# A change to a kernel

A Trainium2 kernel in raw Bass. Each change is traced through the code before it is run; then its result is given, and at the end why.

## The inputs

From the reference program:

~~~python
kernel_name = 'mk_prb_d1_jaxref_r8_7a434a'
_drawn_inputs = setup_inputs
def setup_inputs(seed: int=0):
    np.random.seed(seed)
    _w = jnp.asarray
    def _L0_attn_setup():
        import jax, jax.numpy as jnp
        import numpy as np
        B, N, D = (8, 128, 512)
        H = 8
        HEAD_DIM = D // H
        E = HEAD_DIM // H
        key = jax.random.key(seed)
        ks = jax.random.split(key, 7)
        s = 0.02
        return {'x': jax.random.normal(ks[0], (B, N, D), dtype=jnp.float32), 'Wqk_w': jax.random.normal(ks[1], (2 * HEAD_DIM, D), dtype=jnp.float32) * s, 'Wqk_b': jnp.zeros((2 * HEAD_DIM,), dtype=jnp.float32), 'Wv_w': jax.random.normal(ks[2], (HEAD_DIM, D), dtype=jnp.float32) * s, 'Wv_b': jnp.zeros((HEAD_DIM,), dtype=jnp.float32), 'Wo_w': jax.random.normal(ks[3], (D, HEAD_DIM), dtype=jnp.float32) * s, 'Wo_b': jnp.zeros((D,), dtype=jnp.float32)}
    _L0_attn_in = _L0_attn_setup()
    def _L0_ffn_setup():
        import jax, jax.numpy as jnp
        import numpy as np
        TOP_K = 2
        key = jax.random.key(seed)
        k0, k1, k2 = jax.random.split(key, 3)
        B, S, D, H, E = (4, 256, 512, 512, 8)
        sc = 1.0 / np.sqrt(D).astype(np.float32)
        x = jax.random.normal(k0, (B, S, D), dtype=jnp.float32)
        W_gate = jax.random.normal(k1, (D, E), dtype=jnp.float32) * sc
        b_gate = jnp.zeros((E,), dtype=jnp.float32)
        W_e = jax.random.normal(k2, (E, D, H), dtype=jnp.float32) * sc
        b_e = jnp.zeros((E, H), dtype=jnp.float32)
        return {'x': x, 'W_gate': W_gate, 'b_gate': b_gate, 'W_e': W_e, 'b_e': b_e}
    _L0_ffn_in = _L0_ffn_setup()
    _d = {'L0_attn_x': _L0_attn_in['x'], 'L0_attn_Wqk_w': _L0_attn_in['Wqk_w'], 'L0_attn_Wqk_b': _L0_attn_in['Wqk_b'], 'L0_attn_Wv_w': _L0_attn_in['Wv_w'], 'L0_attn_Wv_b': _L0_attn_in['Wv_b'], 'L0_attn_Wo_w': _L0_attn_in['Wo_w'], 'L0_attn_Wo_b': _L0_attn_in['Wo_b'], 'L0_ffn_W_gate': _L0_ffn_in['W_gate'], 'L0_ffn_b_gate': _L0_ffn_in['b_gate'], 'L0_ffn_W_e': _L0_ffn_in['W_e'], 'L0_ffn_b_e': _L0_ffn_in['b_e']}
    _x0 = _d['L0_attn_x']
    _d['L0_attn_x'] = jax.random.normal(jax.random.fold_in(jax.random.key(seed), 1), (4, 512, 512), dtype=_x0.dtype)
    del _x0
    return _d
def setup_inputs(seed=0):
    import zlib
    import numpy as np
    out = dict(_drawn_inputs(seed))
    spreads = {'L0_attn_Wqk_b': (0.0, 0.8),
     'L0_attn_Wv_b': (0.0, 0.8),
     'L0_attn_Wo_b': (0.0, 0.1),
     'L0_ffn_b_gate': (0.0, 0.1),
     'L0_ffn_b_e': (0.0, 0.1)}
    factors = {'L0_attn_Wqk_w': 8.0, 'L0_attn_Wv_w': 8.0, 'L0_attn_Wo_w': 8.0}
    for name, (base, spread) in spreads.items():
        noise = np.random.default_rng([zlib.crc32(name.encode()), seed]).standard_normal(out[name].shape)
        drawn = base * np.exp(spread * noise) if base else spread * noise
        out[name] = jnp.asarray(drawn.astype(out[name].dtype))
    for name, factor in factors.items():
        out[name] = (out[name] * factor).astype(out[name].dtype)
    return out
~~~

## The kernel

This version passes the check below. Parts that the changes do not touch are left out, as marked.

~~~python
from contextlib import ExitStack
import concourse.bass as bass
from concourse import mybir
F32 = mybir.dt.float32
F32R = mybir.dt.float32r
BF16 = mybir.dt.bfloat16
F16 = mybir.dt.float16
I32 = mybir.dt.int32
U32 = mybir.dt.uint32
ALU = mybir.AluOpType
ACT = mybir.ActivationFunctionType
AX = mybir.AxisListType
P = 128
B, N, D = 4, 512, 512
T = B * N
NT = T // P
KC = D // P
H, HE = 8, 8
HD = H * HE
G = 2
HG = H // G
NE, F = 8, 512
QT = N // P
NS = (2 * T + NE * (P - 1)) // P
NSE = NS + NS % 2
NC = 2 * NT
EPS = 1e-5
BY_128 = 1.5 * 2.0 ** 30
VC = HE + 1
V0 = 2 * HD
GC = V0 + H * VC
PW = GC + NE
RI = 6
RW = 5
RING = 3
GROUPS = ((0, 2), (2, 4), (4, 6), (6, 8), (8, 12), (12, 16))
RX = 14
XF = 12
LATE = 4
NW = 2 * LATE
SCALES_AT = {0: 4, 2: 5}
SPLIT_STEP = dict(zip((5, 7, 9, 11, 13, 15), range(NW - 2)))
W_STEP = {0: 0, 1: 1, 3: 2, 5: 3, 7: 4, 9: 5, 11: 6, 12: 7}
LATE_STEP = {13: (LATE,), 14: (LATE + 1,), 15: (LATE + 2, LATE + 3)}
TOPS_AT = {8: (0,), **{i: (2 * i - 17, 2 * i - 16) for i in range(9, NT)}}
AFTER = NE - 1
K_LAY, Q_LAY = (0, 1, 1, 1), (0, 2, 0, 2)
FREE_0, FREE_1 = NT, 2 * NT
SCORES_AT = 5, 21
FIRST_UNIT_AT = NS - 2
assert SCORES_AT[0] + H * QT // 2 <= SCORES_AT[1] and SCORES_AT[1] + H * QT // 2 <= FIRST_UNIT_AT
FIRST_HALF, HALVES = 2, 48
BY_ROWS = [(b, g) for b in range(B - 1) for g in range(G)]
def attention_and_experts(nc, x, wqk, bqk, wv, bv, wo, bo, wg, bg, we, be, out):
    x_rows = x.rearrange("b n d -> (b n) d")
    out_rows = out.rearrange("b n d -> (b n) d")
    xn_dram = nc.dram_tensor("xn_rows", (T, D), F32).ap()
    y_dram = nc.dram_tensor("expert_rows", (NS * P, F), F32).ap()
    ctx = ExitStack()
    with ctx:
        def sb(name, shape, dt, where=ctx):
            return where.enter_context(nc.sbuf_tensor(name, shape, dt))
        def sem(name):
            return ctx.enter_context(nc.semaphore(name))
        ident = sb("ident", [P, P], F32)
        ones = sb("ones", [P, P], BF16)
        const_era = ExitStack()
        before = sb("before", [P, P], BF16, const_era)
# ... lines 69 to 94 left out
        row_in = sb("row_in", [P, RI, D], F32, rows_era)
# ... lines 96 to 111 left out
        t_hi = sb("t_hi", [P, 2, D], F32R, turned_era)
        t_lo = sb("t_lo", [P, 2, D], F32R, turned_era)
# ... lines 114 to 153 left out
        ps_l = ctx.enter_context(nc.psum_tensor("ps_l", [P, 4, 512], F32))
        ps_r = ctx.enter_context(nc.psum_tensor("ps_r", [P, RING, 512], F32))
        ps_o = ctx.enter_context(nc.psum_tensor("ps_o", [P, 512], F32))
        ps_y, ps_t = ps_l[:, 0:2, :], ps_l[:, 2:4, :]
# ... lines 158 to 185 left out
        w_in = [sem(f"w_in{s}") for s in range(RW)]
        late_in = [sem(f"late_in{s}") for s in range(NE - LATE)]
        w_hi_made = sem("w_hi_made")
        w_lo_made = sem("w_lo_made")
        bias_e_in = [sem(f"bias_e_in{k}") for k in range(2)]
        mask_ready = sem("mask_ready")
        ramp_ready = sem("ramp_ready")
        counted = sem("counted")
        experts_known = sem("experts_known")
        hot_ready = sem("hot_ready")
        pairs_ready = sem("pairs_ready")
        values_hot = sem("values_hot")
        tokens_found = sem("tokens_found")
        gather_ready = sem("gather_ready")
        rows_in = [sem(f"rows_in{s}") for s in range(RI)]
        rows_turned = sem("rows_turned")
        rows_hi = sem("rows_hi")
        rows_lo = sem("rows_lo")
        y_made = sem("y_made")
        y_biased = sem("y_biased")
        y_done = sem("y_done")
        y_out = [sem(f"y_out{s}") for s in range(4)]
        k_laid = [sem(f"k_laid{b}") for b in range(B)]
        q_laid = [sem(f"q_laid{b}") for b in range(B)]
        misc_filled = sem("misc_filled")
        freed_by_act = sem("freed_by_act")
        freed_by_dve = sem("freed_by_dve")
        scores_ready = sem("scores_ready")
        max_laid = sem("max_laid")
        max_moved = sem("max_moved")
        logits_ready = sem("logits_ready")
        exp_done = sem("exp_done")
        pv_done = sem("pv_done")
        values_wide = sem("values_wide")
        o_kept = sem("o_kept")
        o_laid = sem("o_laid")
        acc_in = [sem(f"acc_in{i}") for i in range(NT)]
# ... lines 223 to 228 left out
        def first_values(b):
            return v_first[:, b - 1] if b else v_first_0[:]
        def second_values(b):
            return v_second[:, QT * (b - 1):QT * b] if b else v_second_0[:]
        def unit_jobs(b, u):
            plan = {(0, 2): [("max", 1, 1)], (0, 3): [("k", 3, 0)], (0, 4): [("k", 3, 1)], (0, 5): [("q", 3, 0)], (0, 7): [("q", 3, 1)],
                    (1, 0): [("max", 2, 0)], (2, 0): [("max", 2, 1)], (2, 5): [("max", 3, 0)], (3, 2): [("max", 3, 1)]}.get((b, u), [])
            if b == B - 1:
                return plan + {2: [("o", b - 1, 0)], 3: [("turn", b - 1, 0)], 4: [("out", b - 1, 0), ("out", b - 1, 1)],
                               5: [("out", b - 1, 2)], 6: [("out", b - 1, 3), ("o", b, 0)]}.get(u, [])
            last = {2: [("o", b - 1, 0)], 3: [("turn", b - 1, 0)], 4: [("out", b - 1, 0)], 5: [("out", b - 1, 1)],
                    6: [("out", b - 1, 2)], 7: [("out", b - 1, 3)]}.get(u, [])
            return plan + (last if b >= 1 else [])
        def tile_jobs(n):
            return {14: [("max", 0, 0)], 18: [("k", 1, 0), ("k", 1, 1)],
                    20: [("q", 1, 0), ("q", 1, 1)], 22: [("max", 0, 1)], 30: [("max", 1, 0)], 32: [("k", 2, 0), ("k", 2, 1)],
                    34: [("q", 2, 0), ("q", 2, 1)], FIRST_UNIT_AT: [("first", 0, j) for j in range(HG)]}.get(n, [])
        def batch_scores(b, first, count):
            return [("score", b, HG * (a // (HG * QT)) + a % HG, a // HG % QT) for a in range(first, first + count)]
        def tile_scores(n):
            for b in range(2):
                k = n - SCORES_AT[b]
                if 0 <= k < H * QT // 2 and k % 2 == 0:
                    return batch_scores(b, 2 * k, HG)
            return []
        def tile_maxima(n):
            for b in range(2):
                k = n - SCORES_AT[b]
                if 0 <= k < H * QT // 2:
                    return batch_scores(b, 2 * k, 2)
            return []
        def spread_scores():
            halves = [[] for t in range(2 * 2 * HG * B)]
            left = [("score", b, g * HG + j, i) for b in range(2, B) for g in range(G) for i in range(QT) for j in range(HG)]
            for k in range(HALVES):
                t = FIRST_HALF + k
                for n in range(2 * H * QT * k // HALVES, 2 * H * QT * (k + 1) // HALVES):
                    taken = [item[2] % HG for item in halves[t]] + [2 * (t % 2), 2 * (t % 2) + 1]
                    item = [item for item in left if item[2] % HG not in taken][0]
                    left.remove(item)
                    halves[t].append(item)
            return halves
        half_scores = spread_scores()
        TAIL = ("o", 0), ("o", 1), ("turn", 0), ("out", 0), ("turn", 1), ("out", 1), ("out", 2), ("out", 3)
        LAST = 2 * HG * B - 1
        query_halves = [slice(N // 2 * part, N // 2 * (part + 1)) for part in range(2)]
        ring = [("k", 0, 0), ("k", 0, 1), ("q", 0, 0), ("q", 0, 1)]
        for n in range(NS):
            ring += tile_scores(n) + tile_jobs(n)
        for b in range(B):
            for u in range(2 * HG):
                t = 2 * (2 * HG * b + u)
                ring += half_scores[t] + unit_jobs(b, u) + half_scores[t + 1]
        in_tiles = 4 + sum(len(tile_scores(n) + tile_jobs(n)) for n in range(NS))
        last_jobs = [job for u in range(HG, 2 * HG) for job in unit_jobs(B - 1, u)]
        in_bank = {item: n % (RING + 1) if n < in_tiles else (n - in_tiles) % RING for n, item in enumerate(ring)}
        in_bank |= {job: n % (RING - 1) for n, job in enumerate(last_jobs)}
        user_before = {item: [other for other in ring[:n] if in_bank[other] == in_bank[item]][-1:] for n, item in enumerate(ring)}
        KEPT = ("k", "q", "max", "turn", "first")
        score_no = {item: n for n, item in enumerate(item for item in ring if item[0] == "score")}
        misc_no = {item: n for n, item in enumerate(item for item in ring if item[0] != "score")}
        act_no = {item: n for n, item in enumerate(item for item in ring if item[0] in KEPT)}
        dve_no = {item: n for n, item in enumerate(item for item in ring if item[0] not in KEPT)}
        group_scores = {(b, g): [item for item in ring if item[0] == "score" and item[1] == b and item[2] // HG == g] for b in range(B) for g in range(G)}
        def ring_bank(item):
            return ps_r[:, in_bank[item], :] if in_bank[item] < RING else ps_o[:]
        def wait_kept(eng, item):
            if item[0] in KEPT:
                eng.wait_ge(freed_by_act, act_no[item] + 1)
            else:
                eng.wait_ge(freed_by_dve, dve_no[item] + 1)
        def wait_bank(eng, item):
            for other in user_before[item]:
                wait_kept(eng, other)
        def wait_moved(eng, b, g):
            eng.wait_ge(max_moved, 16 * 2 * QT * (G * b + g + 1))
        def wait_filled(eng, job):
            eng.wait_ge(misc_filled, misc_no[job] + 1)
        def wait_tail(eng, kind, part):
            eng.wait_ge(misc_filled, len(misc_no) + TAIL.index((kind, part)) + 1)
        def logit_pair(half):
            return (ps_t, ps_y)[half]
        def last_sums(part):
            return (ps_o[:], ps_r[:, RING - 1, :])[part]
        def tail_bank(i):
            return (ps_l[:, 2, :], ps_r[:, 2, :], ps_o[:], ps_l[:, 3, :])[i]
        def v_columns(ap):
            return ap[:, :, V0:GC].rearrange("p c (h e) -> p c h e", e=VC)
        ramp_ps, lower_ps = ps_t[:, 0, 0:NSE], ps_t[:, 0, NE * NE:2 * NE * NE].rearrange("p (e f) -> p e f", e=NE)
        pairs_ps, tokens_ps = ps_t[:, 0, P:2 * P], ps_t[:, 0, 3 * P + 2 * NC:3 * P + 3 * NC]
        ramp_pairs = pairs_ps.bitcast(F16).rearrange("p (c k) -> p c k", k=2)
        token_pairs = tokens_ps[:, 0:NC // 2].bitcast(F16).rearrange("p (j k) -> p j k", k=2)
        place = ps_t[:, 0, 2 * P:2 * P + NT * NE].rearrange("p (i e) -> p i e", e=NE)
        slot_f = ps_t[:, 0, 3 * P:3 * P + NC].rearrange("p (r i) -> p r i", r=2)
        assert NSE <= NE * NE and 2 * NE * NE <= P and NT * NE <= P and T <= 2 ** 11 and (NT - 2) % 2 == 0
        slot_t = ps_t[:, 0, 3 * P + NC:3 * P + 2 * NC].rearrange("p (r i) -> p r i", r=2)
        wp_ps = ps_r[:, 0:2, :].rearrange("p a (c n) -> p (a c) n", c=2)[:, :, 0:3 * HD]
        def x_buf(i):
            at = i % RX
            if at < RI:
                return row_in[:, at, :]
            return w_split[:, NE - 1, (at - RI) // KC, (at - RI) % KC, :].bitcast(F32)
        def x_landed(eng, i):
            eng.wait_ge(x_in[i % RX], 16 * (i // RX + 1))
        gate_ps = ps_y[:, 0, 0:KC * NE]
        gate_t = gate_ps.rearrange("p (e c) -> p c e", c=KC)
        wo_ps = ps_t[:, 1, :].rearrange("k (c p) -> k c p", c=KC)
        bias_ps = ps_y[:, 1, 0:PW]
        gate_raw = w_split[0:KC, NE - 2, 1, 0:2, :].bitcast(F32).rearrange("c a n -> c (a n)")
        bias_row = w_split[0:1, NE - 2, 1, 2, 0:PW].bitcast(F32)
        one_row = w_split[0:1, NE - 2, 1, 3, 0:P].bitcast(F32)
        def by_columns(w):
            return w[:].rearrange("k (p c) -> k c p", c=KC)
        def weight_buf(n):
            return w_split[:, NE - 2, 0, n, :].bitcast(F32)
        def norm_group(i):
            return [first <= i < end for first, end in GROUPS].index(True)
        def lay_out(eng, step, steps, b, which):
            s, first, hi_at, lo_at, laid = ((0, 0.0, (2, 10), 18, q_laid[b]) if which == "q" else
                                            (1, 1.0, (2, 18), 10, k_laid[b]))
            exact = proj[:, QT * b:QT * (b + 1), 0:2 * HD].rearrange("p i (h e s) -> p i h e s", e=HE, s=2)[:, :, :, :, s]
            heads = lay[(Q_LAY if which == "q" else K_LAY)[b]][:].rearrange("p i (h c) -> p i h c", c=32)
            for at in hi_at:
                eng.tensor_copy(heads[:, :, :, at:at + HE].bitcast(F32R), exact).then_inc(step, 1)
            eng.memset(heads[:, :, :, 0:2], first).then_inc(step, 1)
            steps[0] += 3
            eng.wait_ge(step, steps[0])
            eng.tensor_tensor(heads[:, :, :, lo_at:lo_at + HE], exact, heads[:, :, :, hi_at[0]:hi_at[0] + HE],
                              ALU.subtract).then_inc(laid, 1)
        block = ctx.enter_context(nc.Block())
        @block.sync
        def _(sp):
            def load_x(i):
                if i >= RX:
                    sp.wait_ge(xn_made, i - RX + 1)
                sp.dma_start(x_buf(i), x_rows[i * P:(i + 1) * P, :]).then_inc(x_in[i % RX], 16)
            def load_w(c):
                if c >= RW:
                    sp.wait_ge(w_hi_made, c - RW + 1)
                e, half = divmod(c, 2)
                src = we[e].rearrange("(c p) h -> p c h", p=P)[:, 2 * half:2 * half + 2, :]
                sp.dma_start(w_split[:, e, 1, 2 * half:2 * half + 2, :].bitcast(F32), src).then_inc(w_in[c % RW], 16)
            def load_late(e):
                if e == NE - 1:
                    sp.wait_ge(xn_made, RX)
                sp.dma_start(w_split[:, e, 1, :, :].bitcast(F32), we[e].rearrange("(c p) h -> p c h", p=P)).then_inc(late_in[e - LATE], 16)
# ... lines 375 to 385 left out
            def load_bias_e(k):
                es = slice(NE // 2 * k, NE // 2 * (k + 1))
                sp.dma_start(bias_e[:, es, :], be[es, :].rearrange("(a e) h -> a e h", a=1).to_broadcast([P, NE // 2, F])).then_inc(bias_e_in[k], 16)
            sp.wait_ge(projected, NT)
            sp.wait_ge(proj_kept, NT)
            load_bias_e(0)
            sp.wait_ge(rows_turned, 2)
            load_bias_e(1)
            def move_max(b, g):
                if (b, g) != (0, 0):
                    sp.wait_ge(max_moved, 16 * 2 * QT * (G * b + g))
                wait_kept(sp, ("max", b, g))
                for s in range(2):
                    for i in range(QT):
                        rows = slice((s * QT + i) * HG, (s * QT + i + 1) * HG)
                        sp.dma_start(q_t[b][s:P:32, g, i * P:(i + 1) * P].bitcast(F32), max_rows[rows, g, :].bitcast(F32)).then_inc(max_moved, 16)
            MOVES_AT = {15: (0, 0), 23: (0, 1), 31: (1, 0)}
# ... lines 403 to 407 left out
            def load_acc(i):
                sp.dma_start(acc[:, i, :], x_rows[i * P:(i + 1) * P, :]).then_inc(acc_in[i], 16)
            def store(i):
                if i < NT - QT:
                    wait_kept(sp, ("out", i // QT, i % QT))
                elif i < NT - 1:
                    sp.wait_ge(res_made, i - (NT - QT) + 1)
                else:
                    sp.wait_ge(last_made, 1)
                sp.dma_start(out_rows[i * P:(i + 1) * P, :], res[:, i % 4, :]).then_inc(res_out[i % 4], 16)
# ... lines 418 to 431 left out
        def _(pool):
            steps = [0]
            def link(ins):
                steps[0] += 1
                ins.then_inc(pool_step, 1)
                pool.wait_ge(pool_step, steps[0])
# ... lines 438 to 450 left out
            def root(g):
                ts = slice(*GROUPS[g])
                pool.wait_ge(var_ready, g + 1)
                link(pool.tensor_scalar(small[:, 0, ts], mv[:, ts, 1], EPS, None, ALU.add))
                pool.tensor_tensor(small[:, 2, ts], small[:, 0, ts], small[:, 4, ts], ALU.pow).then_inc(root_ready, 1)
            def pool_scales(g):
                ts = slice(*GROUPS[g])
                mean, d, r, a, s = mv[:, ts, 0], small[:, 0, ts], small[:, 2, ts], small[:, 1, ts], small[:, 3, ts]
                pool.wait_ge(var_ready, g + 1)
                link(pool.tensor_scalar(d, mv[:, ts, 1], EPS, None, ALU.add))
                link(pool.tensor_tensor(r, d, small[:, 4, ts], ALU.pow))
                link(pool.tensor_tensor(a, r, d, ALU.mult))
                link(pool.tensor_tensor(d, a, r, ALU.mult))
                link(pool.tensor_scalar(a, d, 0.5, -1.5, ALU.mult, ALU.add))
                link(pool.tensor_tensor(s, a, r, ALU.mult))
                pool.tensor_tensor(small[:, 6, ts], mean, s, ALU.mult).then_inc(norm_ready, 1)
                pool.tensor_scalar(small[:, 5, ts], s, -1.0, None, ALU.mult).then_inc(norm_ready, 1)
            def low_half(c):
                e, half = divmod(c, 2)
                pool.wait_ge(w_in[c % RW], 16 * (c // RW + 1))
                pool.wait_ge(w_hi_made, c + 1)
                cs = slice(2 * half, 2 * half + 2)
                pool.tensor_tensor(w_split[:, e, 1, cs, :], w_split[:, e, 1, cs, :].bitcast(F32), w_split[:, e, 0, cs, :].bitcast(F32),
                                   ALU.subtract).then_inc(w_lo_made, 1)
            for w in (wp_hi, wp_lo):
                pool.memset(v_columns(w[:])[:, :, :, HE].bitcast(F32), 0.0).then_inc(sums_ready, 1)
# ... lines 477 to 484 left out
            pool.tensor_copy(weight_buf(2).rearrange("p (c r k) -> p c r k", c=KC, r=2),
                             weight_buf(3)[:, 0:KC * HD].rearrange("p (c k) -> p c k", c=KC).unsqueeze(2).to_broadcast([P, KC, 2, HD])).then_inc(wo_doubled, 1)
            pool.wait_ge(consts_ready, 6)
            pool.tensor_copy(ramp_2[:], ramp[:].unsqueeze(2).to_broadcast([P, P, 2])).then_inc(pairs_ready, 1)
# ... lines 489 to 505 left out
            def gather(n):
                if n >= RI:
                    pool.wait_ge(rows_turned, n - RI + 1)
                pool.indirect_dma_start(row_in[:, n % RI, :], None, xn_dram,
                                        bass.IndirectOffsetOnAxis(ap=gather_i[:, n:n + 1], axis=0)).then_inc(rows_in[n % RI], 16)
            for n in range(RI):
                if n == 3:
# ... lines 513 to 516 left out
            def widen(b):
                tiles = slice(QT * b, QT * (b + 1))
                heads = proj[:, tiles, V0:GC].rearrange("p i (g j e) -> p i g j e", g=G, e=VC)
                pool.tensor_copy(first_values(b)[:, :, 0:VC], heads[:, 0, 0]).then_inc(values_wide, 1)
                pool.tensor_copy(second_values(b)[:, :, :, VC:2 * VC], heads[:, :, 1]).then_inc(values_wide, 1)
# ... lines 522 to 554 left out
            def add_rows(i, r):
                if r == 0:
                    pool.wait_ge(acc_in[i], 16)
                else:
                    pool.wait_ge(y_added[i], 16)
                pool.indirect_dma_start(acc[:, i, :], None, y_dram,
                                        bass.IndirectOffsetOnAxis(ap=slots_i[:, r, i:i + 1], axis=0),
                                        compute_op=ALU.add).then_inc(y_added[i], 16)
# ... lines 563 to 570 left out
        def _(act):
            def row(ap):
                return ap.rearrange("(a d) -> a d", a=1).to_broadcast([P, ap.shape[0]])
# ... lines 574 to 578 left out
            def one(ap):
                return ap.rearrange("(a d) -> a d", a=1)
            act.dma_start(bias_row[:, 0:2 * HD], one(bqk)).then_inc(biases_in, 16)
            act.dma_start(bias_row[:, V0:GC].rearrange("p (h e) -> p h e", e=VC)[:, :, 0:HE], one(bv).rearrange("a (h e) -> a h e", e=HE)).then_inc(biases_in, 16)
            act.dma_start(bias_row[:, GC:PW], one(bg)).then_inc(biases_in, 16)
            act.dma_start(weight_buf(3)[:, 0:KC * HD], wo.rearrange("(p c) k -> p (c k)", c=KC)).then_inc(wo_in, 16)
            def split_w(c):
                e, half = divmod(c, 2)
                if c < NW:
                    act.wait_ge(w_in[c % RW], 16 * (c // RW + 1))
                else:
                    act.wait_ge(late_in[e - LATE], 16)
                act.activation(w_split[:, e, 0, 2 * half:2 * half + 2, :], w_split[:, e, 1, 2 * half:2 * half + 2, :].bitcast(F32),
                               ACT.Copy).then_inc(w_hi_made, 1)
            def hi(i):
                act.wait_ge(turned, i + 1)
                if i >= 2:
                    act.wait_ge(projected, i - 1)
                act.activation(t_hi[:, i % 2, :], ps_t[:, i % 2, :], ACT.Copy).then_inc(hi_made, 1)
            def projection_halves():
                act.wait_ge(weights_turned, 1)
                act.activation(wp_hi[:, :, 0:V0], wp_ps[:, :, 0:V0], ACT.Copy).then_inc(weights_split, 1)
                act.activation(v_columns(wp_hi[:])[:, :, :, 0:HE], wp_ps[:, :, V0:3 * HD].rearrange("p c (h e) -> p c h e", e=HE),
                               ACT.Copy).then_inc(weights_split, 1)
            for i in range(NT):
                act.wait_ge(norm_ready, 2 * (norm_group(i) + 1))
# ... lines 605 to 612 left out
                if i == 1:
                    act.wait_ge(gate_turned, 1)
                    act.activation(wp_hi[:, :, GC:PW], gate_t, ACT.Copy).then_inc(weights_split, 1)
                if i >= 1:
                    hi(i - 1)
                if i == 1:
                    act.wait_ge(bias_spread, 1)
                    act.activation(bias_p[:], bias_ps, ACT.Copy).then_inc(bias_kept, 1)
                if i == 2:
                    act.dma_start(bias_o[:], row(bo)).then_inc(bias_o_in, 16)
                if i in SPLIT_STEP:
                    split_w(SPLIT_STEP[i])
            hi(NT - 1)
            act.wait_ge(consts_ready, 6)
            act.wait_ge(lo_made, NT - 1)
            act.wait_ge(pairs_ready, 2)
            act.activation(ramp_ps, ramp[:, 0:NSE], ACT.Copy).then_inc(ramp_ready, 1)
            act.activation(pairs_ps, ramp_2[:].rearrange("p c k -> p (c k)").bitcast(F32), ACT.Copy).then_inc(ramp_ready, 1)
            act.activation(tokens_ps[:, 0:NC // 2], token_2[:].rearrange("p r i -> p (r i)").bitcast(F32), ACT.Copy).then_inc(ramp_ready, 1)
            act.activation(lower_ps, lower[:], ACT.Copy).then_inc(ramp_ready, 1)
            for c in range(NW - 2, NW):
                split_w(c)
            act.wait_ge(bias_o_in, 16)
            act.activation(bias_o[:], bias_o[:], ACT.Copy, scale=0.5).then_inc(half_bias, 1)
            act.wait_ge(wo_turned, 1)
            act.activation(by_columns(wo_hi), wo_ps, ACT.Copy).then_inc(wo_split, 1)
            for c in range(NW, NW + 4):
                split_w(c)
            def rows_high(n):
                act.wait_ge(rows_turned, n + 1)
                if n >= 2:
                    act.wait_ge(y_made, n - 1)
                act.activation(t_hi[:, n % 2, :], ps_t[:, n % 2, :], ACT.Copy).then_inc(rows_hi, 1)
            def relu(n):
                act.wait_ge(y_biased, n + 1)
                act.activation(row_mid[:, n % 4, :], row_mid[:, n % 4, :], ACT.Relu, scale=0.5).then_inc(y_relu, 1)
            def keep(kind, b, g):
                job = (kind, b, g)
                wait_filled(act, job)
                if kind == "first":
                    act.wait_ge(y_made, FREE_1)
                    act.activation(probs[:, 0, g, :], ring_bank(job), ACT.Exp).then_inc(freed_by_act, 1)
                    return
                if kind == "k":
                    if b == 2:
                        act.wait_ge(y_made, FREE_1)
                    dst = k_t[b][:, g, :]
                elif kind == "q" or kind == "max" and (b, g) not in BY_ROWS:
                    dst = q_t[b][:, g, :]
                elif kind == "max":
                    if b >= 1:
                        wait_moved(act, b - 1, g)
                    act.activation(max_rows[:, g, :], ring_bank(job)[0:2 * QT * HG, 0:P], ACT.Copy).then_inc(freed_by_act, 1)
                    return
                else:
                    if b >= 1:
                        wait_filled(act, ("out", b - 1, QT - 1))
                    dst = o_t[:]
                act.activation(dst, ring_bank(job), ACT.Copy).then_inc(freed_by_act, 1)
            def exponentials(n, half):
                act.wait_ge(logits_ready, 2 * n + half - 1)
                if n == 1:
                    act.wait_ge(y_made, NS)
                if half == 0 and n >= 2:
                    act.wait_ge(pv_done, n - 1)
                for cs in query_halves if (n, half) == (LAST, 1) else [slice(0, N)]:
                    act.activation(probs[:, n % 2, 2 * half:2 * half + 2, cs], logit_pair(half)[:, :, cs], ACT.Exp).then_inc(exp_done, 1)
# ... lines 680 to 696 left out
            def keep_o(units):
                act.wait_ge(pv_done, units)
                b = (units - 1) // (2 * HG)
                if b >= 1:
                    wait_filled(act, ("o", b - 1, 0))
                act.activation(o_sum[:, 0, :], ps_o[:], ACT.Copy).then_inc(o_kept, 1)
            for b in range(B):
                for u in range(2 * HG):
# ... lines 705 to 714 left out
            for part in range(2):
                act.wait_ge(pv_done, LAST + 1 + part)
                act.activation(o_sum[:, 1, query_halves[part]], last_sums(part)[:, query_halves[part]], ACT.Copy).then_inc(o_kept, 1)
            wait_filled(act, ("out", B - 2, QT - 1))
            for part in range(2):
                wait_tail(act, "turn", part)
                act.activation(o_t[:, query_halves[part]], ps_y[:, part, query_halves[part]], ACT.Copy).then_inc(o_kept, 1)
            act.wait_ge(res_out[(NT - 1) % 4], 16 * ((NT - 1) // 4))
            wait_tail(act, "out", QT - 1)
            act.activation(res[:, (NT - 1) % 4, :], tail_bank(QT - 1), ACT.Copy).then_inc(last_made, 1)
        @block.vector
        def _(dve):
            steps = [0]
            def link(ins):
                steps[0] += 1
                ins.then_inc(dve_step, 1)
                dve.wait_ge(dve_step, steps[0])
            def moments(i):
                x_landed(dve, i)
                link(dve.bn_stats(stats[:, i % 4, :], x_buf(i)))
                dve.bn_aggr(mv[:, i, :], stats[:, i % 4, :]).then_inc(dve_step, 1)
                steps[0] += 1
            def variance(g):
                ts = slice(*GROUPS[g])
                dve.wait_ge(dve_step, steps[0])
                dve.tensor_scalar(ps_o[:, ts], mv[:, ts, 1], EPS, None, ALU.add).then_inc(var_ready, 1)
            ENDS = {end - 1 for first, end in GROUPS[2:]}
            def later_moments(i):
                x_landed(dve, i)
                link(dve.bn_stats(stats[:, i % 4, :], x_buf(i)))
                dve.bn_aggr(mv[:, i, :], stats[:, i % 4, :]).then_inc(var_ready if i in ENDS else dve_step, 1)
                steps[0] += i not in ENDS
            def scales(g):
                ts = slice(*GROUPS[g])
                r, mean = small[:, 2, ts], mv[:, ts, 0]
                d, a, c, s = (ps_o[:, k * NT:(k + 1) * NT][:, ts] for k in range(4))
                dve.wait_ge(var_ready, g + 1)
                dve.wait_ge(root_ready, g + 1)
                link(dve.scalar_tensor_tensor(out=a, in0=r, scalar=-0.5, in1=d, op0=ALU.mult, op1=ALU.mult))
                link(dve.scalar_tensor_tensor(out=c, in0=r, scalar=1.0, in1=a, op0=ALU.mult, op1=ALU.mult))
                link(dve.scalar_tensor_tensor(out=s, in0=c, scalar=1.5, in1=r, op0=ALU.add, op1=ALU.mult))
                dve.scalar_tensor_tensor(out=small[:, 6, ts], in0=mean, scalar=-1.0, in1=s,
                                         op0=ALU.mult, op1=ALU.mult).then_inc(norm_ready, 1)
                dve.tensor_copy(small[:, 5, ts], s).then_inc(norm_ready, 1)
            def low(i):
                dve.wait_ge(hi_made, i + 1)
                if i >= 2:
                    dve.wait_ge(projected, i - 1)
                dve.tensor_tensor(t_lo[:, i % 2, :], ps_t[:, i % 2, :], t_hi[:, i % 2, :].bitcast(F32),
                                  ALU.subtract).then_inc(lo_made, 1)
            def keep_proj(i):
                dve.wait_ge(projected, i + 1)
                if i == 0:
                    dve.wait_ge(bias_kept, 1)
                dve.tensor_tensor(proj[:, i, :], ps_y[:, i % 2, 0:PW], bias_p[:], ALU.add).then_inc(proj_kept, 1)
            def top(i):
                dve.wait_ge(proj_kept, i + 1)
                logits = proj[:, i, GC:PW]
                link(dve.max(top_v[:, i, :], logits))
                dve.max_index(top_i[:, i, :], top_v[:, i, :], logits).then_inc(dve_step, 1)
                steps[0] += 1
# ... lines 776 to 784 left out
            dve.wait_ge(weights_split, 2)
            dve.tensor_tensor(wp_lo[:, :, 0:V0], wp_ps[:, :, 0:V0], wp_hi[:, :, 0:V0].bitcast(F32), ALU.subtract).then_inc(weights_split, 1)
            dve.tensor_tensor(v_columns(wp_lo[:])[:, :, :, 0:HE], wp_ps[:, :, V0:3 * HD].rearrange("p c (h e) -> p c h e", e=HE),
                              v_columns(wp_hi[:])[:, :, :, 0:HE].bitcast(F32), ALU.subtract).then_inc(weights_split, 1)
            dve.wait_ge(weights_split, 5)
            dve.tensor_tensor(wp_lo[:, :, GC:PW], gate_t, wp_hi[:, :, GC:PW].bitcast(F32),
                              ALU.subtract).then_inc(weights_split, 1)
            scales(1)
            ahead = {0: (5, 6), 1: (7, 8)}
# ... lines 794 to 803 left out
            def choose(first, end, chosen):
                ts = slice(first, end)
                dve.wait_ge(dve_step, steps[0])
                link(dve.tensor_copy(top_f[:, :, ts], top_i[:, ts, 0:2].rearrange("p i r -> p r i")))
                link(dve.tensor_tensor(pick[:, :, ts], ramp[:, 0:NE].unsqueeze(1).unsqueeze(1).to_broadcast([P, 2, end - first, NE]),
                                       top_f[:, :, ts].unsqueeze(3).to_broadcast([P, 2, end - first, NE]), ALU.is_equal))
                dve.tensor_reduce(chosen, pick[:, :, ts].rearrange("p r i e -> p i e r"), AX.X, ALU.max).then_inc(mask_ready, 1)
# ... lines 811 to 842 left out
            link(dve.scalar_tensor_tensor(out=ecol[:, 2, :], in0=ecol[:, 1, :], scalar=-BY_128, in1=ecol[:, 0, :], op0=ALU.add, op1=ALU.add))
            link(dve.tensor_scalar(ecol[:, 3, :], ecol[:, 2, :], 1.0 / P, None, ALU.mult))
            dve.tensor_copy(slots_i[:], slot_f).then_inc(dve_step, 1)
            steps[0] += 1
            link(dve.tensor_tensor(te_cmp[:], ecol[:, 3:4, :].to_broadcast([P, NS, NE]),
                                   ramp_ps[:, 0:NS].unsqueeze(2).to_broadcast([P, NS, NE]), ALU.is_le))
            link(dve.tensor_reduce(te_f[:], te_cmp[:], AX.X, ALU.add))
            dve.tensor_scalar(expert_i[:], te_f[:], float(NE - 1), None, ALU.min).then_inc(experts_known, 1)
            def late_low(c):
                e, half = divmod(c, 2)
                dve.wait_ge(late_in[e - LATE], 16)
                dve.wait_ge(w_hi_made, c + 1)
                cs = slice(2 * half, 2 * half + 2)
                dve.tensor_tensor(w_split[:, e, 1, cs, :], w_split[:, e, 1, cs, :].bitcast(F32), w_split[:, e, 0, cs, :].bitcast(F32),
                                  ALU.subtract).then_inc(w_lo_made, 1)
            dve.wait_ge(wo_split, 1)
            dve.tensor_tensor(by_columns(wo_lo), wo_ps, by_columns(wo_hi).bitcast(F32), ALU.subtract).then_inc(wo_split, 1)
            def rows_low(n):
                dve.wait_ge(rows_hi, n + 1)
                dve.tensor_tensor(t_lo[:, n % 2, :], ps_t[:, n % 2, :], t_hi[:, n % 2, :].bitcast(F32),
                                  ALU.subtract).then_inc(rows_lo, 1)
            for c in range(NW, NW + 2):
                late_low(c)
            dve.wait_ge(experts_known, 1)
            def maximum(item):
                kind, b, h, i = item
                dve.wait_ge(scores_ready, score_no[item] + 1)
                if b >= 2 and item == group_scores[b, 0][0]:
                    dve.wait_ge(max_laid, 2 * (b - 1))
                dve.tensor_reduce(row_max[:, b % 2, h, i:i + 1], ring_bank(item), AX.X, ALU.max).then_inc(freed_by_dve, 1)
            def lay_max(b, g):
                wait_kept(dve, group_scores[b, g][-1])
                mx = row_max[:, b % 2, HG * g:HG * (g + 1), :].rearrange("p h i -> p i h")
                if (b, g) in BY_ROWS:
                    if b >= 1:
                        wait_filled(dve, ("max", b - 1, g))
                    high, rest = max_cols[:, g, 0], max_cols[:, g, 1]
                else:
                    dve.wait_ge(q_laid[b], 1)
                    heads = lay[Q_LAY[b]][:].rearrange("p i (h c) -> p i h c", c=32)[:, :, HG * g:HG * (g + 1), :]
                    high, rest = heads[:, :, :, 0], heads[:, :, :, 1]
                link(dve.tensor_scalar(high.bitcast(F32R), mx, -1.0, None, ALU.mult))
                dve.scalar_tensor_tensor(out=rest, in0=mx, scalar=-1.0, in1=high, op0=ALU.mult, op1=ALU.subtract).then_inc(max_laid, 1)
            for n in range(NS + 1):
                if n < NS:
# ... lines 888 to 907 left out
            def lay_sums(bank, ts):
                count = ts.stop - ts.start
                sums = bank.rearrange("p (i j c) -> p i j c", j=HG, c=32)[:, ts, :, 0:G * VC].rearrange("p i j (g e) -> p i j g e", g=G)
                exact = o_exact[:, ts].rearrange("p i (g j e) -> p i g j e", g=G, e=HE)
                link(dve.reciprocal(o_inv[:, ts], sums[:, :, :, :, HE]))
                link(dve.tensor_tensor(exact[:, :, 0], sums[:, :, :, 0, 0:HE],
                                       o_inv[:, ts, :, 0].unsqueeze(3).to_broadcast([P, count, HG, HE]), ALU.mult))
                return dve.tensor_tensor(exact[:, :, 1], sums[:, :, :, 1, 0:HE],
                                         o_inv[:, ts, :, 1].unsqueeze(3).to_broadcast([P, count, HG, HE]), ALU.mult)
            def lay_both(b):
                job = ("o", b, 0)
                wait_filled(dve, job)
                if b >= 1:
                    wait_filled(dve, ("turn", b - 1, 0))
                lay_sums(ring_bank(job), slice(0, QT)).then_inc(freed_by_dve, 1)
                wait_kept(dve, job)
                link(dve.tensor_copy(o_tok[:, :, 0:HD].bitcast(F32R), o_exact[:]))
                dve.tensor_tensor(o_tok[:, :, HD:2 * HD], o_exact[:], o_tok[:, :, 0:HD], ALU.subtract).then_inc(o_laid, 1)
            def lay_o(b, g):
                job = ("o", b, g)
# ... lines 928 to 937 left out
                dve.tensor_tensor(o_tok[:, :, HD + g * HG * HE:HD + (g + 1) * HG * HE], o_exact[:, :, cs],
                                  o_tok[:, :, cs], ALU.subtract).then_inc(o_laid, 1)
            def result(b, i):
                n = QT * b + i
                job = ("out", b, i)
                dve.wait_ge(y_added[n], 32)
                if n >= 4:
                    dve.wait_ge(res_out[n % 4], 16 * (n // 4))
                wait_filled(dve, job)
                dve.tensor_tensor(res[:, n % 4, :], ring_bank(job), acc[:, n, :], ALU.add).then_inc(freed_by_dve, 1)
            def serve(jobs):
                for kind, b, g in jobs:
                    if kind == "o":
                        if b < B - 1:
                            lay_both(b)
                        else:
                            lay_o(b, g)
                    elif kind == "out":
                        result(b, g)
# ... lines 957 to 965 left out
            def lay_half(piece):
                wait_tail(dve, "o", piece)
                tiles = range(QT // 2 * piece, QT // 2 * (piece + 1))
                ts = slice(tiles[0], tiles[-1] + 1)
                cs = slice(HG * HE, 2 * HG * HE)
                sums = ps_r[:, piece, :].rearrange("p (i j c) -> p i j c", j=HG, c=32)
                exact = o_exact[:, :, cs].rearrange("p i (j e) -> p i j e", e=HE)
                link(dve.reciprocal(o_inv[:, ts, :, 0], sums[:, ts, :, HE]))
                link(dve.tensor_tensor(exact[:, ts], sums[:, ts, :, 0:HE], o_inv[:, ts, :, 0].unsqueeze(3).to_broadcast([P, QT // 2, HG, HE]), ALU.mult))
                link(dve.tensor_copy(o_tok[:, ts, cs].bitcast(F32R), o_exact[:, ts, cs]))
                dve.tensor_tensor(o_tok[:, ts, HD + HG * HE:HD + 2 * HG * HE], o_exact[:, ts, cs], o_tok[:, ts, cs],
                                  ALU.subtract).then_inc(o_laid, 1)
            for piece in range(2):
                lay_half(piece)
# ... lines 980 to 986 left out
        def _(pe):
            def unread_ones(count):
                for _ in range(count):
                    pe.matmul(ps_r[:, 2, :], ones[:], ones[:].unsqueeze(1).to_broadcast([P, KC, P]), start=True, stop=True)
# ... lines 991 to 1005 left out
            def turn(i):
                pe.wait_ge(xn_made, i + 1)
                if i >= 2:
                    pe.wait_ge(lo_made, i - 1)
                for c in range(KC):
                    mm = pe.transpose(ps_t[:, i % 2, c * P:(c + 1) * P], row_mid[:, i % 4, c * P:(c + 1) * P], ident[:])
                mm.then_inc(turned, 1)
# ... lines 1013 to 1065 left out
            def scores(item):
                kind, b, h, i = item
                g, rows = h // HG, slice(32 * (h % HG), 32 * (h % HG) + 32)
                if item == group_scores[b, g][0]:
                    wait_kept(pe, ("k", b, g))
                    wait_kept(pe, ("q", b, g))
                wait_bank(pe, item)
                pe.matmul(ring_bank(item), q_t[b][rows, g, i * P:(i + 1) * P], k_t[b][rows, g, :], start=True, stop=True).then_inc(scores_ready, 1)
            def first_logits(job):
                rows = slice(32 * job[2], 32 * job[2] + 32)
                wait_moved(pe, 0, 0)
                wait_bank(pe, job)
                pe.matmul(ring_bank(job), k_t[0][rows, 0, 0:P], q_t[0][rows, 0, :], start=True, stop=True).then_inc(misc_filled, 1)
            def logits(b, u, half):
# ... lines 1080 to 1085 left out
                else:
                    pe.wait_ge(rows_lo, NS)
                if kt == 0 and half == 0:
                    if (b, g) in BY_ROWS:
# ... lines 1090 to 1097 left out
            def values(b, u):
# ... lines 1099 to 1104 left out
                if n == 0:
                    wait_kept(pe, [item for item in ring if in_bank[item] == RING][-1])
                elif u == 0 or (b, u) == (B - 1, HG):
                    pe.wait_ge(o_kept, b + u // HG)
                both = b < B - 1
                if u == 0 and both:
                    pe.wait_ge(values_wide, 2 * (b + 3 if b else 2))
                by_halves = (b, g) == (B - 1, G - 1)
                if by_halves and kt == 0:
                    wait_kept(pe, [item for item in ring if in_bank[item] == RING - 1][-1])
                for part, cs in enumerate(query_halves if by_halves else [slice(0, N)]):
                    if n == LAST and part == 1:
# ... lines 1117 to 1128 left out
            def last_rows(part):
                pe.wait_ge(y_added[NT - 1], 32)
                pe.wait_ge(exp_done, 2 * LAST - 1)
                cs = query_halves[part]
                pe.matmul(tail_bank(QT - 1)[:, cs], ident[:], acc[:, NT - 1, cs], start=(part == 0), stop=False)
            def unread(count, columns=D, bank=ps_r[:, 2, :]):
                for _ in range(count):
                    pe.matmul(bank[:, 0:columns], ones[:], ones[:].unsqueeze(1).to_broadcast([P, columns // P, P]), start=True, stop=True)
# ... lines 1137 to 1153 left out
            unread(12)
            for job in ring[0:2]:
                fill(*job)
            unread(1)
            pe.wait_ge(values_hot, 1)
            for c in range(NC):
                g, r, k = c // 4, c // 2 % 2, c % 2
                if c % 4 == 0:
                    pe.wait_ge(hot_ready, g + 1)
                j = r * NT // 2 + g
                mm = pe.matmul(ps_y[:, 1, 0:NSE], hot_row[:, j, :, k], hot_val[:, j, :, k], start=(c == 0), stop=(c == NC - 1))
            mm.then_inc(tokens_found, 1)
            for job in ring[2:4]:
                fill(*job)
            unread(10, D, ps_y[:, 0, :])
            def turn_rows(n):
                pe.wait_ge(rows_in[n % RI], 16 * (n // RI + 1))
                if n >= 2:
                    pe.wait_ge(rows_lo, n - 1)
                elif n == 1:
                    pe.wait_ge(wo_split, 2)
                for c in range(KC):
                    mm = pe.transpose(ps_t[:, n % 2, c * P:(c + 1) * P], row_in[:, n % RI, c * P:(c + 1) * P], ident[:])
                mm.then_inc(rows_turned, 1)
            pe.wait_ge(experts_known, 1)
            turn_rows(0)
            for n in range(NS):
                last = max(1, min(n, NE - 1))
                e = pe.value_load(expert_i[0:1, n:n + 1], min_val=0, max_val=last)
                if n + 1 < NS:
                    turn_rows(n + 1)
                pe.wait_ge(rows_hi, n + 1)
                pe.wait_ge(rows_lo, n + 1)
                if n >= 2:
                    pe.wait_ge(y_biased, n - 1)
                if n < NE:
                    pe.wait_ge(w_hi_made, 2 * (n + 1))
                    pe.wait_ge(w_lo_made, 2 * (n + 1))
                k = 0
                for c in range(KC):
                    ks = slice(c * P, (c + 1) * P)
                    for a, w in ((t_hi, 0), (t_hi, 1), (t_lo, 0)):
                        rhs = w_split[:, 0:last + 1, w, c, :][:, bass.ds(e, 1), :].rearrange("p a h -> p (a h)")
                        mm = pe.matmul(ps_y[:, n % 2, :], a[:, n % 2, ks], rhs, start=(k == 0), stop=(k == 3 * KC - 1))
                        k += 1
                mm.then_inc(y_made, 1)
                for item in tile_scores(n):
                    scores(item)
                for job in tile_jobs(n):
                    if job[0] == "first":
                        first_logits(job)
                    else:
                        fill(*job)
            for b in range(B):
                for u in range(2 * HG):
                    n = 2 * HG * b + u
                    if n == 0:
                        continue
                    logits(b, u, 0)
                    for item in half_scores[2 * n]:
# ... lines 1214 to 1252 left out
_INS = ['L0_attn_x', 'L0_attn_Wqk_w', 'L0_attn_Wqk_b', 'L0_attn_Wv_w', 'L0_attn_Wv_b', 'L0_attn_Wo_w', 'L0_attn_Wo_b',
        'L0_ffn_W_gate', 'L0_ffn_b_gate', 'L0_ffn_W_e', 'L0_ffn_b_e']
_OUTS = [((B, N, D), 'float32')]
def kernel(**inputs):
# ... lines 1257 to 1262 left out
    for name in _INS:
        a = _np.ascontiguousarray(inputs[name])
        arrays[f"in_{name}_dram"] = a
        args.append(nc.dram_tensor(f"in_{name}_dram", a.shape, _mybir.dt.from_np(a.dtype), kind="ExternalInput").ap())
    for i, (shape, dtype) in enumerate(_OUTS):
        dt = _mybir.dt.from_np(_np.dtype(dtype))
        args.append(nc.dram_tensor(f"out_{i}_dram", shape, dt, kind="ExternalOutput").ap())
# ... lines 1270 to 1273 left out
~~~

## The check

Each version is built for the chip and then run in the instruction-level simulator with its race detector on. The run must end, and the outputs must be finite and agree with the reference within bounds. A version can fail by a data race, a semaphore race, a deadlock, NaN or inf, wrong values, a read of memory that it has not written, or a refusal by the build. The simulator fills memory that was never written with NaN and refuses most reads of bytes that still belong to an earlier tile.

## Change 1, to the kernel above

~~~diff
--- before.py
+++ after.py
@@ -201,6 +201,9 @@
         rows_turned = sem("rows_turned")
         rows_hi = sem("rows_hi")
         rows_lo = sem("rows_lo")
+        half_turned = sem("half_turned")
+        half_hi = sem("half_hi")
+        half_lo = sem("half_lo")
         y_made = sem("y_made")
         y_biased = sem("y_biased")
         y_done = sem("y_done")
@@ -306,6 +309,7 @@
             eng.wait_ge(misc_filled, misc_no[job] + 1)
         def wait_tail(eng, kind, part):
             eng.wait_ge(misc_filled, len(misc_no) + TAIL.index((kind, part)) + 1)
+        first_half_2 = ps_r[:, in_bank[ring[0]], 0:D // 2]
         def logit_pair(half):
             return (ps_t, ps_y)[half]
         def last_sums(part):
@@ -639,6 +643,12 @@
             for c in range(NW, NW + 4):
                 split_w(c)
             def rows_high(n):
+                if n == 0:
+                    act.wait_ge(half_turned, 1)
+                    act.activation(t_hi[:, 0, 0:D // 2], ps_t[:, 0, 0:D // 2], ACT.Copy).then_inc(half_hi, 1)
+                    act.wait_ge(rows_turned, 1)
+                    act.activation(t_hi[:, 0, D // 2:D], first_half_2, ACT.Copy).then_inc(rows_hi, 1)
+                    return
                 act.wait_ge(rows_turned, n + 1)
                 if n >= 2:
                     act.wait_ge(y_made, n - 1)
@@ -858,6 +868,14 @@
             dve.wait_ge(wo_split, 1)
             dve.tensor_tensor(by_columns(wo_lo), wo_ps, by_columns(wo_hi).bitcast(F32), ALU.subtract).then_inc(wo_split, 1)
             def rows_low(n):
+                if n == 0:
+                    dve.wait_ge(half_hi, 1)
+                    dve.tensor_tensor(t_lo[:, 0, 0:D // 2], ps_t[:, 0, 0:D // 2], t_hi[:, 0, 0:D // 2].bitcast(F32),
+                                      ALU.subtract).then_inc(half_lo, 1)
+                    dve.wait_ge(rows_hi, 1)
+                    dve.tensor_tensor(t_lo[:, 0, D // 2:D], first_half_2, t_hi[:, 0, D // 2:D].bitcast(F32),
+                                      ALU.subtract).then_inc(rows_lo, 1)
+                    return
                 dve.wait_ge(rows_hi, n + 1)
                 dve.tensor_tensor(t_lo[:, n % 2, :], ps_t[:, n % 2, :], t_hi[:, n % 2, :].bitcast(F32),
                                   ALU.subtract).then_inc(rows_lo, 1)
@@ -1172,18 +1190,29 @@
                     pe.wait_ge(rows_lo, n - 1)
                 elif n == 1:
                     pe.wait_ge(wo_split, 2)
+                if n == 0:
+                    wait_kept(pe, ring[0])
                 for c in range(KC):
-                    mm = pe.transpose(ps_t[:, n % 2, c * P:(c + 1) * P], row_in[:, n % RI, c * P:(c + 1) * P], ident[:])
+                    at = ps_t[:, n % 2, c * P:(c + 1) * P]
+                    if n == 0 and c >= KC // 2:
+                        at = first_half_2[:, (c - KC // 2) * P:(c - KC // 2 + 1) * P]
+                    mm = pe.transpose(at, row_in[:, n % RI, c * P:(c + 1) * P], ident[:])
+                    if n == 0 and c == KC // 2 - 1:
+                        mm.then_inc(half_turned, 1)
                 mm.then_inc(rows_turned, 1)
             pe.wait_ge(experts_known, 1)
             turn_rows(0)
             for n in range(NS):
                 last = max(1, min(n, NE - 1))
                 e = pe.value_load(expert_i[0:1, n:n + 1], min_val=0, max_val=last)
-                if n + 1 < NS:
+                if 0 < n < NS - 1:
                     turn_rows(n + 1)
-                pe.wait_ge(rows_hi, n + 1)
-                pe.wait_ge(rows_lo, n + 1)
+                if n == 0:
+                    pe.wait_ge(half_hi, 1)
+                    pe.wait_ge(half_lo, 1)
+                else:
+                    pe.wait_ge(rows_hi, n + 1)
+                    pe.wait_ge(rows_lo, n + 1)
                 if n >= 2:
                     pe.wait_ge(y_biased, n - 1)
                 if n < NE:
@@ -1192,6 +1221,10 @@
                 k = 0
                 for c in range(KC):
                     ks = slice(c * P, (c + 1) * P)
+                    if n == 0 and c == KC // 2:
+                        turn_rows(1)
+                        pe.wait_ge(rows_hi, 1)
+                        pe.wait_ge(rows_lo, 1)
                     for a, w in ((t_hi, 0), (t_hi, 1), (t_lo, 0)):
                         rhs = w_split[:, 0:last + 1, w, c, :][:, bass.ds(e, 1), :].rearrange("p a h -> p (a h)")
                         mm = pe.matmul(ps_y[:, n % 2, :], a[:, n % 2, ks], rhs, start=(k == 0), stop=(k == 3 * KC - 1))
~~~

### Trace

1. The hunks in order.
- Three semaphores are added: `half_turned`, `half_hi`, `half_lo`.
- `first_half_2 = ps_r[:, in_bank[ring[0]], 0:D // 2]` names 256 fp32 columns of one ring bank.
- `rows_high(0)` becomes two ACT copies: `ps_t[:, 0, 0:256]` and `first_half_2`, into the two halves of `t_hi[:, 0]`.
- `rows_low(0)` becomes two DVE subtractions into the halves of `t_lo[:, 0]`.
- `turn_rows(0)` waits for `ring[0]` to be kept, and sends c=2,3 to the ring bank.
- `turn_rows(1)` moves from before tile 0's matmuls to the middle of them. Tile 0's matmuls wait on the half semaphores first and on `rows_hi`, `rows_lo` at c=2.

2. Which bank is it? `ring[0]` is `("k", 0, 0)`, n=0, and `in_tiles` exceeds 4, so `in_bank` is 0 % 4 = 0. The view is `ps_r[:, 0, 0:256]`, 1 KiB of a 2 KiB bank. Two transposes of 128 columns fill columns 0:128 and 128:256 exactly. The index c - KC//2 takes 0 and 1. Shapes match `t_hi[:, 0, 256:512]`.

3. Is the bank's previous content still wanted? `fill` for `ring[0]` writes it on PE before `turn_rows(0)`. Its reader is ACT `keep("k", 0, 0)`, which copies to `k_t[0]` and increments `freed_by_act`. `act_no[ring[0]]` is 0, so the new PE wait is `freed_by_act >= 1`. All increments of that semaphore come from ACT in FIFO order, and the first belongs to this job. The overwrite is ordered after the read.

4. Can that wait hang? PE stops before the c=0 transpose until ACT has kept `ring[0]`. If ACT issued `rows_high(0)` first, ACT would sit on `half_turned >= 1` and neither would move. The ACT lines that order `keep` against `rows_high(0)` fall in the omitted lines 680 to 696, so this is partly undecidable. What is printed: `keep` for "k" with b=0 waits only on `misc_filled`, and PE issues all four fills before `turn_rows(0)`. Banks 0, 1, 2, 3 are distinct, so the fills need no keep. No printed line places `rows_high(0)` first, and the fills stand ahead of the experts wait, where an early keep fits. A residual risk remains.

5. Who uses bank 0 next? The first scores come at n=5 (`SCORES_AT[0]`); `ring[4]` has bank 4 % 4 = 0. Its `user_before` is `ring[0]` only, which knows nothing of the borrowed transposes. Is there a race with the ACT and DVE reads of `first_half_2`? PE at n=0, c=2 has already waited `rows_hi >= 1` and `rows_lo >= 1`, both attached to the last reads of that view. The n=5 matmul is later on PE, so the hole in `wait_bank` is covered.

6. PSUM collisions in the split. After c=1 PE raises `half_turned`; it is attached to that matmul, and the Trainium skill's TensorE page gives program-order completion for matmuls. ACT then reads `ps_t[:, 0]` (`ps_l` bank 2) while PE writes `ps_r` bank 0. Different banks. DVE reads `ps_l` bank 2 only after `half_hi`, when ACT has finished there; ACT may then be on `ps_r` bank 0, again a different bank. ACT reads bank 0 after `rows_turned >= 1`, DVE reads it after `rows_hi >= 1`. No two engines share a bank at once. Tile 0's matmuls write `ps_y[:, 0]` (`ps_l` bank 0), and `turn_rows(1)` writes `ps_l` bank 3.

7. Does `turn_rows(1)` inside the open group spoil it? The group has 12 matmuls, k=0..11; after c=1, k is 6. The four transposes go to `ps_t[:, 1]`. By the PSUM page of the Trainium skill, clearing is limited to the bank written, so partial sums and bits in `ps_y[:, 0]` stay. The next matmul has start=False and adds. `e` is read before and only reused.

8. SBUF halves at tile 0. For c=0,1 PE reads `t_hi[:, 0, 0:256]` and `t_lo[:, 0, 0:256]`; `half_hi >= 1` and `half_lo >= 1` cover the writers. ACT and DVE may still be writing 256:512, which is disjoint. For c=2,3 the waits on `rows_hi` and `rows_lo` come first. Earlier readers of both buffers are the projections on PE, all before the transposes; ACT reaches its write through `half_turned` and DVE through `half_hi`, so no old reader is left.

9. Ordering with tiles 1 and 2. `turn_rows(1)` keeps its waits on `rows_in[1]` and `wo_split >= 2`, so `wo_ps` in bank 3 is finished. It runs before the wait on `rows_hi`, and ACT's second half depends only on `rows_turned >= 1`. `rows_high(1)` waits `rows_turned >= 2`, which now comes mid-tile, before `y_made` of tile 0, as before. At n=1 `turn_rows(2)` waits `rows_lo >= 1`, and PE has passed `half_hi` and `half_lo`, so every reader of `ps_t[:, 0]` is done. `rows_high(2)` still waits `y_made >= 1`; `rows_low(2)` follows it through `rows_hi >= 3`.

10. Loop bounds: n=0 gives no call at the top but the inner one turns tile 1. n=1 turns 2, a middle n=20 turns 21, n=NS-2 turns NS-1, n=NS-1 none. Each tile is turned once, so `rows_turned` still ends at NS and `0 < n < NS - 1` loses nothing.

11. Other users of the delayed counter. SP waits `rows_turned >= 2` before `load_bias_e(1)`; later is only more conservative, and PE reaches that count without any bias. If DVE waits on that load for `y_biased` of tile 0, tile 0's matmuls do not need it, because PE first asks `y_biased` at n=2. `gather(6)` waits `rows_turned >= 1`, raised by c=3, the last read of `row_in[:, 0]`. No cycle.

12. Data left in `ps_t[:, 0]`: columns 256:512 are no longer overwritten by tile 0. Does anybody read them? `rows_high(0)` and `rows_low(0)` take only 0:256 there, and tile 2 writes all 512. Routing values read earlier are covered by `experts_known`, since the DVE copy of `slot_f` precedes its increment.

13. Operand legality: ACT reads fp32 PSUM and writes SBUF; DVE takes one PSUM and one SBUF input, as the unsplit form does. Each of the new semaphores has one producer and one increment. The visible semaphores total below the 256 on the core, of which some are reserved.

14. Forecast: the riskiest access is the transpose into `ps_r` bank 0, closed behind by `wait_kept(pe, ring[0])` and ahead by the `rows_lo >= 1` wait in tile 0. The only unclosed point is ACT's unprinted order of keeping `ring[0]`. A clean run is the likelier outcome, with a deadlock as the alternative.

Verdict before the run: it passes the check (chance of passing: 83 in 100).

### Result

The version passed the check.

## Why change 1 passed

A near version failed with a data race:

~~~text
PsumBankConflict: PSUM bank conflict (core 0): Activation READ(ps_l) and the earlier PE WRITE(ps_l) both use PSUM bank 2, partitions 0-31, and nothing orders them: the earlier instruction is PE instruction #386 and engine Activation is only synchronized with PE instructions through #384.
Prior Instruction I-3498 :  PE Matmult out=[dt.float32@ps_l_set+1408:[[2048, 128], [1, 128]]] in=[dt.float32@ident_set:[[128, 128], [1, 128]], dt.float32@row_in_set+384:[[3072, 128], [1, 128]]] start_tensor_calc=True stop_tensor_calc=True is_transpose=True tile_size=(128, 128) tile_position=(0, 0)  update:S[rows_turned]++1
[cut]
~~~

From that version to this one:

~~~diff
--- before.py
+++ after.py
@@ -310,4 +310,5 @@
         def wait_tail(eng, kind, part):
             eng.wait_ge(misc_filled, len(misc_no) + TAIL.index((kind, part)) + 1)
+        first_half_2 = ps_r[:, in_bank[ring[0]], 0:D // 2]
         def logit_pair(half):
             return (ps_t, ps_y)[half]
@@ -647,5 +648,5 @@
                     act.activation(t_hi[:, 0, 0:D // 2], ps_t[:, 0, 0:D // 2], ACT.Copy).then_inc(half_hi, 1)
                     act.wait_ge(rows_turned, 1)
-                    act.activation(t_hi[:, 0, D // 2:D], ps_t[:, 0, D // 2:D], ACT.Copy).then_inc(rows_hi, 1)
+                    act.activation(t_hi[:, 0, D // 2:D], first_half_2, ACT.Copy).then_inc(rows_hi, 1)
                     return
                 act.wait_ge(rows_turned, n + 1)
@@ -873,5 +874,5 @@
                                       ALU.subtract).then_inc(half_lo, 1)
                     dve.wait_ge(rows_hi, 1)
-                    dve.tensor_tensor(t_lo[:, 0, D // 2:D], ps_t[:, 0, D // 2:D], t_hi[:, 0, D // 2:D].bitcast(F32),
+                    dve.tensor_tensor(t_lo[:, 0, D // 2:D], first_half_2, t_hi[:, 0, D // 2:D].bitcast(F32),
                                       ALU.subtract).then_inc(rows_lo, 1)
                     return
@@ -1190,6 +1191,11 @@
                 elif n == 1:
                     pe.wait_ge(wo_split, 2)
+                if n == 0:
+                    wait_kept(pe, ring[0])
                 for c in range(KC):
-                    mm = pe.transpose(ps_t[:, n % 2, c * P:(c + 1) * P], row_in[:, n % RI, c * P:(c + 1) * P], ident[:])
+                    at = ps_t[:, n % 2, c * P:(c + 1) * P]
+                    if n == 0 and c >= KC // 2:
+                        at = first_half_2[:, (c - KC // 2) * P:(c - KC // 2 + 1) * P]
+                    mm = pe.transpose(at, row_in[:, n % RI, c * P:(c + 1) * P], ident[:])
                     if n == 0 and c == KC // 2 - 1:
                         mm.then_inc(half_turned, 1)
~~~

The easiest break is ACT reading the first half of tile 0 while PE still transposes the second half. `half_turned` fires at c=1, and c=2 and c=3 follow on PE with no wait. The line that keeps this right is `at = first_half_2[:, (c - KC // 2) * P:(c - KC // 2 + 1) * P]`. It sends c=2 and c=3 to `ps_r` bank 0, while ACT and then DVE read `ps_t[:, 0]`, which is `ps_l` bank 2.

The near version kept all four transposes in `ps_t[:, 0]`. Its message names PE #386, writing `ps_l_set+1408`. As 1408 = 2·512 + 384, that is c=3 in bank 2. Activation was synchronized only through #384, the c=1 transpose that raises `half_turned`. The reader is likely the first-half copy in `rows_high`. Disjoint columns did not help: the PSUM page of the Trainium skill guards by bank × quadrant, and the message reports the bank.

The borrowed bank is closed on both sides. `wait_kept(pe, ring[0])` orders the transposes after ACT's keep of `("k", 0, 0)`. The waits on `rows_hi` and `rows_lo` at `c == KC // 2` put both readers before the scores at n=5, whose `user_before` names only `ring[0]`.

On a chip. No chip run of this version is shown, and a pass in the simulator leaves that open.

The trace in hindsight. The forecast was right. Step 6 decided it: the two halves sit in different banks, so no two engines meet in one. Steps 3 and 5 close the borrowed bank before and after.

Step 8 has one false phrase, "Earlier readers of both buffers are the projections on PE". DVE's `low(14)` also reads `t_hi[:, 0]`, since 14 % 2 = 0. ACT is ordered after it by `act.wait_ge(lo_made, NT - 1)`, a count of 15 that includes i=14, so the step's conclusion stands.

Step 4 rested on left-out ACT lines and left a possible deadlock open. The run ended, so ACT's keep of `ring[0]` does not wait behind `rows_high(0)`.

To carry over. When a PSUM tile's handoff is split so that a reader starts on one half while PE fills the other, check that the halves lie in different banks, or at least in different quadrants. If a bank is borrowed for this, check the wait on its previous reader and the wait before its next writer, because the ring's own bookkeeping does not know of the loan.
